# Reordering the epilogue of the gated cross-attention kernel so that scores, attention, softmax and the first head's output projection interleave, with smaller reorderings at the end of the prologue and in the tail

A Trainium2 kernel in raw Bass, reviewed for correctness before it was run.

## The reference

~~~python
import numpy as np
import jax
import jax.numpy as jnp
def _softmax(x, axis=-1):
    return jax.nn.softmax(x, axis=axis)
def _gelu(x):
    return jax.nn.gelu(x, approximate=True)
def _silu(x):
    return jax.nn.silu(x)
def _sigmoid(x):
    return jax.nn.sigmoid(x)
def _layernorm(x, axis=-1, eps=1e-05):
    m = jnp.mean(x, axis=axis, keepdims=True)
    v = jnp.var(x, axis=axis, keepdims=True)
    return (x - m) / jnp.sqrt(v + eps)
def _scatter_add(tgt, idx, src, axis=0):
    return tgt.at[idx].add(src)
def _segment_sum(src, seg, n):
    return jax.ops.segment_sum(src, seg, n)
kernel_name = 'mk_flamingo_gated_d1_seqx_r8_16f9f3'
def setup_inputs(seed: int=0):
    np.random.seed(seed)
    _w = jnp.asarray
    def _rec_inputs():
        import jax
        import jax.numpy as jnp
        _rk = jax.random.key(seed)
        x = 7.22e-05 + 1 * jax.random.normal(jax.random.fold_in(_rk, 1), (8, 128, 512), jnp.float32)
        _lenS = 128 - jax.random.randint(jax.random.fold_in(_rk, 7), (8,), 0, max(1, 128 // 4) + 1, jnp.int32)
        _lenS2 = 128 - jax.random.randint(jax.random.fold_in(_rk, 8), (8,), 0, max(1, 128 // 4) + 1, jnp.int32)
        _ctx_4096P = jax.random.normal(jax.random.fold_in(_rk, 11), (8, 16, 512), jnp.float32)
        _ctx_4096c = jax.random.dirichlet(jax.random.fold_in(_rk, 511), 0.3 * jnp.ones((16,), jnp.float32), (8, 128))
        _ctx_4096t = jnp.einsum('bsk,bkd->bsd', _ctx_4096c, _ctx_4096P)
        _ctx_4096t = _ctx_4096t * jax.lax.rsqrt(jnp.mean(jnp.square(_ctx_4096t)) + 1e-12) * 0.953939
        ctx_4096 = 4.13588e-05 + 0.999923 * (_ctx_4096t + 0.3 * jax.random.normal(jax.random.fold_in(_rk, 611), (8, 128, 512), jnp.float32))
        _validS = jnp.arange(128)[None, :] < _lenS[:, None]
        _validS2 = jnp.arange(128)[None, :] < _lenS2[:, None]
        _causal = jnp.tril(jnp.ones((128, 128), dtype=bool))
        mask_BxSxS2_bk0 = jnp.logical_not(jnp.broadcast_to(_validS2[:, None, :], (8, 128, 128)))
        _g = jax.random.normal(jax.random.fold_in(_rk, 9001), (2, 1), jnp.float32)
        _g = jnp.sign(_g) * jnp.maximum(jnp.abs(_g), 1.0) + (_g == 0) * 1.0
        g_xattn = _g[0]
        g_ffn = _g[1]
        return (x, ctx_4096, mask_BxSxS2_bk0, g_xattn, g_ffn)
    x, ctx_4096, mask_BxSxS2_bk0, g_xattn, g_ffn = _rec_inputs()
    def _L0_xattn_setup():
        import jax, jax.numpy as jnp
        import numpy as np
        B, LQ, LK, D, H, DH = (2, 128, 128, 512, 32, 128)
        EPS = 1e-05
        def _rmsnorm(x, weight):
            var = jnp.mean(jnp.square(x), axis=-1, keepdims=True)
            return x * jax.lax.rsqrt(var + EPS) * weight
        key = jax.random.key(seed)
        ks = jax.random.split(key, 8)
        scale = 0.02
        return {'hidden_states': jax.random.normal(ks[0], (B, LQ, D), jnp.float32), 'key_value_states': jax.random.normal(ks[1], (B, LK, D), jnp.float32), 'attention_mask': jax.random.randint(ks[2], (B, LQ, LK), 0, 2) > 0, 'position_bias': jax.random.normal(ks[3], (H, LQ, LK), jnp.float32), 'ln_weight': jnp.ones((D,), jnp.float32), 'w_q': jax.random.normal(ks[4], (H * DH, D), jnp.float32) * scale, 'w_k': jax.random.normal(ks[5], (H * DH, D), jnp.float32) * scale, 'w_v': jax.random.normal(ks[6], (H * DH, D), jnp.float32) * scale, 'w_out': jax.random.normal(ks[7], (D, H * DH), jnp.float32) * scale}
    _L0_xattn_all = _L0_xattn_setup()
    _L0_xattn_in = {k: v for k, v in _L0_xattn_all.items() if k in ('position_bias', 'ln_weight', 'w_q', 'w_k', 'w_v', 'w_out')}
    del _L0_xattn_all
    def _L0_ffn_setup():
        import jax, jax.numpy as jnp
        import numpy as np
        def _simulate_fp8_e4m3(w):
            return w.astype(jnp.float8_e4m3fn).astype(jnp.float32)
        key = jax.random.key(seed)
        k_x, k_w, k_s, k_b = jax.random.split(key, 4)
        B, S, D_in, D_out = (4, 256, 512, 512)
        x = jax.random.normal(k_x, (B, S, D_in), dtype=jnp.bfloat16)
        w_real = jax.random.normal(k_w, (D_out, D_in), dtype=jnp.float32) * 0.02
        weight_scale = jnp.array([0.001], dtype=jnp.float32)
        weight = _simulate_fp8_e4m3(w_real / weight_scale)
        bias = jax.random.normal(k_b, (D_out,), dtype=jnp.float32) * 0.02
        return {'x': x, 'weight': weight, 'weight_scale': weight_scale, 'bias': bias}
    _L0_ffn_all = _L0_ffn_setup()
    _L0_ffn_in = {k: v for k, v in _L0_ffn_all.items() if k in ('weight', 'weight_scale', 'bias')}
    del _L0_ffn_all
    return {'x': x, 'ctx_4096': ctx_4096, 'mask_BxSxS2_bk0': mask_BxSxS2_bk0, 'g_xattn': g_xattn, 'g_ffn': g_ffn, 'L0_xattn_position_bias': _L0_xattn_in['position_bias'], 'L0_xattn_ln_weight': _L0_xattn_in['ln_weight'], 'L0_xattn_w_q': _L0_xattn_in['w_q'], 'L0_xattn_w_k': _L0_xattn_in['w_k'], 'L0_xattn_w_v': _L0_xattn_in['w_v'], 'L0_xattn_w_out': _L0_xattn_in['w_out'], 'L0_ffn_weight': _L0_ffn_in['weight'], 'L0_ffn_weight_scale': _L0_ffn_in['weight_scale'], 'L0_ffn_bias': _L0_ffn_in['bias']}
def reference(x, ctx_4096, mask_BxSxS2_bk0, g_xattn, g_ffn, L0_xattn_position_bias, L0_xattn_ln_weight, L0_xattn_w_q, L0_xattn_w_k, L0_xattn_w_v, L0_xattn_w_out, L0_ffn_weight, L0_ffn_weight_scale, L0_ffn_bias):
    import jax
    import jax.numpy as jnp
    def _L0_xattn_ref(hidden_states, key_value_states, attention_mask, position_bias, ln_weight, w_q, w_k, w_v, w_out):
        import jax, jax.numpy as jnp
        import numpy as np
        B, LQ, LK, D, H, DH = (2, 128, 128, 512, 32, 128)
        EPS = 1e-05
        def _rmsnorm(x, weight):
            var = jnp.mean(jnp.square(x), axis=-1, keepdims=True)
            return x * jax.lax.rsqrt(var + EPS) * weight
        x = _rmsnorm(hidden_states, ln_weight)
        b, lq, _ = x.shape
        lk = key_value_states.shape[1]
        h_q = (x @ w_q.T).reshape(b, lq, H, DH)
        h_k = (key_value_states @ w_k.T).reshape(b, lk, H, DH)
        h_v = (key_value_states @ w_v.T).reshape(b, lk, H, DH)
        score = jnp.einsum('bqhd,bkhd->bhqk', h_q, h_k)
        score = score + position_bias[None]
        m = attention_mask[:, None]
        score = jnp.where(m, score, -jnp.inf)
        score = jax.nn.softmax(score, axis=-1)
        score = jnp.where(m, score, 0.0)
        attn = jnp.einsum('bhqk,bkhd->bqhd', score, h_v).reshape(b, lq, H * DH)
        out = attn @ w_out.T
        return hidden_states + out
    def _L0_ffn_ref(x, weight, weight_scale, bias):
        import jax, jax.numpy as jnp
        import numpy as np
        def _simulate_fp8_e4m3(w):
            return w.astype(jnp.float8_e4m3fn).astype(jnp.float32)
        out_dtype = x.dtype
        w_deq = (weight * weight_scale).astype(out_dtype)
        out = jnp.einsum('bsi,oi->bso', x, w_deq)
        out = out + bias.astype(out_dtype)
        return out.astype(out_dtype)
    x = x + jnp.tanh(g_xattn[0]) * _L0_xattn_ref(_layernorm(x, axis=-1), ctx_4096, mask_BxSxS2_bk0, L0_xattn_position_bias, L0_xattn_ln_weight, L0_xattn_w_q, L0_xattn_w_k, L0_xattn_w_v, L0_xattn_w_out)
    x = x + jnp.tanh(g_ffn[0]) * _L0_ffn_ref(_layernorm(x, axis=-1), L0_ffn_weight, L0_ffn_weight_scale, L0_ffn_bias)
    return x
_drawn_inputs = setup_inputs
def setup_inputs(seed=0):
    import zlib
    import numpy as np
    out = dict(_drawn_inputs(seed))
    spreads = {'L0_xattn_ln_weight': (1.0, 0.544)}
    factors = {'L0_ffn_bias': 5.963}
    for name, (base, spread) in spreads.items():
        noise = np.random.default_rng([zlib.crc32(name.encode()), seed]).standard_normal(out[name].shape)
        drawn = base * np.exp(spread * noise) if base else spread * noise
        out[name] = jnp.asarray(drawn.astype(out[name].dtype))
    for name, factor in factors.items():
        out[name] = (out[name] * factor).astype(out[name].dtype)
    return out
~~~

## The kernel before

This version passed the check below.

Parts that the change does not touch are left out, as marked.

~~~python
from contextlib import ExitStack
import concourse.bass as bass
from concourse import mybir
ALU = mybir.AluOpType
ACT = mybir.ActivationFunctionType
F32 = mybir.dt.float32
F32R = mybir.dt.float32r
BF16 = mybir.dt.bfloat16
U8 = mybir.dt.uint8
P = 128
BANKS = 8
EPS = 1e-5
MASKED = -3e38
LEAST_MAX = 1e38
LEAST_SUM = 1e-30
UNSPLIT = ("S", "A", "O", "EO", "F")
class Part:
    def __init__(self, steps, first_step, first_split):
        self.steps = steps
        self.first_step = first_step
        self.first_split = first_split
        self.index = {step: n for n, step in enumerate(steps)}
# ... lines 23 to 32 left out
def flamingo_layer(nc, x, ctx_rows, mask, g_xattn, g_ffn, pos_bias, ln_weight, w_q, w_k, w_v, w_out,
                   w_ffn, w_ffn_scale, ffn_bias, out):
    B, L, D = x.shape
    HD = w_q.shape[0]
    H = HD // P
    C = D // P
    PAIRS = H // 2
    LOOPS = PAIRS - 1
    HB = B // 2
    assert L == P and D == 4 * P and HB * P == 512
    def quarters(kind, s):
        return [(kind, s, j) for j in range(B // 2)]
    PROLOGUE = ([("CT", b) for b in range(B)] + [("K", 0, 0), ("K", 0, 1), ("V", 0), ("V", 1), ("V", 2)]
                 + [("XT", b) for b in range(B)]
                + [("Q", 0, 0), ("Q", 0, 1)] + quarters("S", 0) + [("V", 3)])
    SECOND_HEAD = [("K", 1, 0), ("Q", 1, 0), ("Q", 1, 1), ("PT", 0, 0), ("PT", 0, 1), ("K", 1, 1)]
    BODY = (SECOND_HEAD + quarters("A", 0) + quarters("S", 1)
            + [("Q", 0, 0), ("Q", 0, 1), ("K", 0, 0), ("PT", 1, 0), ("K", 0, 1), ("PT", 1, 1)]
            + [("A", 1, 0), ("A", 1, 1), ("S", 0, 0), ("S", 0, 1), ("A", 1, 2), ("A", 1, 3),
               ("S", 0, 2), ("S", 0, 3)]
            + [("V", j) for j in range(B // 2)] + [("O", b) for b in range(B)])
    TAIL = [("O", 0), ("O", 1), ("O", 2), ("O", 3), ("O", 4), ("YT", 0), ("O", 5), ("YT", 1), ("F", 0),
            ("O", 6), ("YT", 2), ("F", 1), ("O", 7), ("YT", 3), ("F", 2), ("YT", 4), ("F", 3),
            ("YT", 5), ("F", 4), ("YT", 6), ("F", 5), ("YT", 7), ("F", 6), ("F", 7)]
    EPILOGUE = (SECOND_HEAD + [("TF", 0), ("TF", 1)] + quarters("A", 0) + quarters("S", 1)
                + [("TF", 2), ("TF", 3)] + [("EO", b) for b in range(6)] + [("PT", 1, 0), ("PT", 1, 1), ("EO", 6)]
                + quarters("A", 1) + [("EO", 7)] + TAIL)
    PROLOGUE_UNITS = [("TK", 0), ("TV", 0), ("TV", 1), ("TQ", 0), ("TK", 1), ("TQ", 1)]
    BODY_UNITS = [("TV", 0), ("TV", 1), ("TO", 0), ("TO", 1), ("TQ", 0), ("TK", 0), ("TK", 1), ("TQ", 1)]
    EPILOGUE_UNITS = [("TO", 0), ("TO", 1)]
    assert len(BODY) % BANKS == 0
    pro = Part(PROLOGUE, 0, 0)
    body = Part(BODY, len(PROLOGUE), pro.splits[-1])
    epi = Part(EPILOGUE, len(PROLOGUE) + LOOPS * len(BODY), pro.splits[-1] + LOOPS * body.splits[-1])
    pro_units = Part(PROLOGUE_UNITS, 0, 0)
    body_units = Part(BODY_UNITS, len(PROLOGUE_UNITS), 0)
    epi_units = Part(EPILOGUE_UNITS, len(PROLOGUE_UNITS) + LOOPS * len(BODY_UNITS), 0)
    with ExitStack() as stack:
        def sb(name, shape, dtype):
            return stack.enter_context(nc.sbuf_tensor(name, shape, dtype))
        def sem(name):
            return stack.enter_context(nc.semaphore(name))
        banks = [stack.enter_context(nc.psum_tensor(f"bank{k}", [P, 512], F32)) for k in range(BANKS)]
        def halves(name, shape):
            whole = sb(name, [P, 2] + shape[1:], F32R)
            return whole[:, 0], whole[:, 1]
        ctxT = halves("ctxT", [P, C, B * P])
        xT = halves("xT", [P, C, B * P])
        wqT = halves("wqT", [P, C, P])
        wkT = halves("wkT", [P, C, P])
        wvT = halves("wvT", [P, C, 2 * P])
        woT = halves("woT", [P, 2, D])
        qkT_whole = sb("qkT", [P, 2, 2, B * P], F32R)
        qkT = (qkT_whole[:, 0], qkT_whole[:, 1])
        v = halves("v", [P, B, 2 * P])
        pT_whole = sb("pT", [P, 2, B, P], F32R)
        pT = (pT_whole[:, 0], pT_whole[:, 1])
        attnT = halves("attnT", [P, 2, B * P])
        wfT = tuple(t[:, :, 0:D] for t in xT)
        acc = sb("acc", [P, B, D], F32)
# ... lines 93 to 158 left out
        attn_hi_ready = sem("attn_hi_ready")
        attn_ready = sem("attn_ready")
        score_half_ready = sem("score_half_ready")
        max_found = sem("max_found")
# ... lines 163 to 173 left out
        x_used = sem("x_used")
        wf_scaled = sem("wf_scaled")
        gated_bias_ready = sem("gated_bias_ready")
        norm_ready = sem("norm_ready")
# ... lines 178 to 184 left out
        def target(part, step):
# ... lines 186 to 188 left out
            if kind in ("CT", "XT", "YT"):
                dst = xT if kind == "XT" else ctxT
                return [t[:, :, n * P:(n + 1) * P] for t in dst] + [four]
            if kind == "TF":
                return [t[:, :, n * P:(n + 1) * P] for t in wfT] + [four]
            if kind == "V":
                return [t[:, 2 * n:2 * n + 2, :] for t in v] + [bank.rearrange("p (b n) -> p b n", b=2)]
            half = step[2]
            if kind in ("Q", "K"):
                row = 0 if kind == "Q" else 1
                return [t[:, row, half * 512:(half + 1) * 512] for t in qkT] + [bank]
            assert kind == "PT"
            return [t[:, half * HB:(half + 1) * HB, :] for t in pT] + [four]
        def weight_unit(units, unit):
# ... lines 203 to 208 left out
            if kind == "TV":
                return source, flat, *[t[:, :, s * P:(s + 1) * P] for t in wvT]
            return source, flat, *(wqT if kind == "TQ" else wkT)
        def blocks(part, step):
            bank = banks[part.bank(step)][:, :].rearrange("p (b t n) -> p b t n", b=2, t=2)
# ... lines 214 to 279 left out
            sp.dma_start(raw[:, 6:8, :], x[6:8].rearrange("b p d -> p b d")).then_inc(x_again_landed[2], 16)
            for b in range(B):
                sp.wait_ge(evacuated, epi.done(("F", b)))
                sp.dma_start(out[b], out_rows[b]).then_inc(out_landed, 16)
            sp.wait_ge(out_landed, 16 * B)
        @block.gpsimd
        def _(pool):
            nc.gpsimd.memset(ident[:, :], 0.0).then_inc(ident_zeroed, 1)
            pool.wait_ge(ident_zeroed, 1)
            nc.gpsimd.affine_select(out=ident[:, :], in_=ident[:, :], compare_op=ALU.not_equal, fill=1.0,
                                    base=0, pattern=[[-1, P]], channel_multiplier=1).then_inc(ident_ready, 1)
            def add_bias_and_mask(s, landed, scores_read):
                pool.wait_ge(pos_landed, landed)
                pool.wait_ge(evacuated, scores_read)
                nc.gpsimd.tensor_tensor(biases, mask_add[:, :, :],
                                        pos[:, s, :].unsqueeze(1).to_broadcast([P, B, P]),
                                        ALU.add).then_inc(bias_ready, 1)
            def normalize_probs(head):
                for half in range(2):
                    pool.wait_ge(recips_ready, 2 * head + half + 1)
                    part = probs[:, half * HB:(half + 1) * HB, :]
                    factor = recips[:, half * HB:(half + 1) * HB].unsqueeze(2).to_broadcast([P, HB, P])
                    nc.gpsimd.tensor_tensor(part, part, factor, ALU.mult).then_inc(probs_ready, 1)
            def weight_lo(units, unit, i=0):
                _, flat, hi, lo = weight_unit(units, unit)
                pool.wait_ge(w_hi_ready, units.done(unit, i))
                nc.gpsimd.tensor_tensor(lo, flat, hi.bitcast(F32), ALU.subtract).then_inc(w_ready, 1)
            def attention_lo(head, s):
                for j in range(B // 2):
                    hi, lo = attn_slot(s, j)
                    pool.wait_ge(attn_hi_ready, 4 * head + j + 1)
                    nc.gpsimd.tensor_tensor(lo, attn_sum[:, j, :, :], hi.bitcast(F32),
                                            ALU.subtract).then_inc(attn_ready, 1)
            for unit in (("TK", 0), ("TV", 0), ("TV", 1), ("TQ", 0)):
                weight_lo(pro_units, unit)
            pool.wait_ge(mask_ready, 1)
            pool.wait_ge(bank_full, pro.done(("CT", 7)))
            add_bias_and_mask(0, 16, pro.done(("CT", 0)))
            weight_lo(pro_units, ("TK", 1))
            weight_lo(pro_units, ("TQ", 1))
            normalize_probs(0)
            with pool.Fori(0, LOOPS) as i:
                for unit in (("TV", 0), ("TV", 1), ("TO", 0), ("TO", 1)):
                    weight_lo(body_units, unit, i)
                weight_lo(body_units, ("TQ", 0), i)
                add_bias_and_mask(1, 16 * i + 16, body.first_step + i * len(BODY))
                weight_lo(body_units, ("TK", 0), i)
                attention_lo(2 * i, 0)
                normalize_probs(2 * i + 1)
                add_bias_and_mask(0, 16 * i + 32, body.done(("S", 1, 3), i))
                attention_lo(2 * i + 1, 1)
                normalize_probs(2 * i + 2)
                weight_lo(body_units, ("TK", 1), i)
                weight_lo(body_units, ("TQ", 1), i)
            weight_lo(epi_units, ("TO", 0))
            weight_lo(epi_units, ("TO", 1))
            add_bias_and_mask(1, 16 * PAIRS, epi.first_step)
            pool.wait_ge(scale_landed, 16)
            for h in range(2):
                pool.wait_ge(wf_landed[h], 16)
                nc.gpsimd.tensor_tensor(wf_raw[:, 2 * h:2 * h + 2, :], wf_raw[:, 2 * h:2 * h + 2, :],
                                        scale_col[:, 0:1].unsqueeze(2).to_broadcast([P, 2, D]),
                                        ALU.mult).then_inc(wf_scaled, 1)
            attention_lo(H - 2, 0)
            normalize_probs(H - 1)
            attention_lo(H - 1, 1)
            pool.wait_ge(tanh_ready, 1)
            pool.wait_ge(bias_landed, 16)
            nc.gpsimd.tensor_tensor(bias_row[:, :], bias_row[:, :],
                                    tanhs[:, 1:2].to_broadcast([P, D]), ALU.mult).then_inc(gated_bias_ready, 1)
            pool.wait_ge(gated_bias_ready, 1)
            for b in range(B):
                pool.wait_ge(evacuated, epi.done(("O", b)))
                nc.gpsimd.tensor_tensor(out_rows[b], acc[:, b, :], bias_row[:, :],
                                        ALU.add).then_inc(out_base_ready, 1)
        @block.scalar
        def _(act):
            act.wait_ge(ident_ready, 1)
            nc.scalar.activation(sqrt_dummy[:, :], ident[:, 0:1], ACT.Sqrt)
            def split_hi(part, step, i=0):
                hi, _, bank = target(part, step)
                act.wait_ge(bank_full, part.done(step, i))
                nc.scalar.activation(hi, bank, ACT.Copy).then_inc(hi_ready, 1)
            def weight_hi(units, unit, last_use=None, i=0):
# ... lines 364 to 367 left out
                nc.scalar.activation(hi, flat, ACT.Copy).then_inc(w_hi_ready, 1)
            def attention_part(part, s, j, i):
                step = ("A", s, j)
                if j >= 2:
                    act.wait_ge(evacuated, part.done(("A", s, j - 2), i))
                act.wait_ge(bank_full, part.done(step, i))
                nc.scalar.activation(attn_part[:, j % 2, :, :], blocks(part, step)[1],
                                     ACT.Copy).then_inc(attn_part_ready, 1)
            def attention_hi(part, s, j, i):
                act.wait_ge(evacuated, part.done(("A", s, j), i))
                nc.scalar.activation(attn_slot(s, j)[0], attn_sum[:, j, :, :],
                                     ACT.Copy).then_inc(attn_hi_ready, 1)
            def attention(part, s, i, between=None):
                attention_part(part, s, 0, i)
                for j in range(1, B // 2):
                    attention_part(part, s, j, i)
                    if j == 1 and between:
                        between()
                    attention_hi(part, s, j - 1, i)
                attention_hi(part, s, B // 2 - 1, i)
            def exps(head):
                for half in range(2):
                    act.wait_ge(max_ready, 2 * head + half + 1)
                    for b in range(half * HB, (half + 1) * HB):
                        last = nc.scalar.activation(probs[:, b, :], probs[:, b, :], ACT.Exp,
                                                    bias=neg_max[:, b:b + 1], accum_out=sums[:, b:b + 1])
                    last.then_inc(exps_ready, 1)
            def normalize_x(b):
                act.wait_ge(x_norm_ready, b // HB + 1)
                nc.scalar.activation(acc[:, b, :], acc[:, b, :], ACT.Identity,
                                     scale=rstd[:, b:b + 1], bias=shift[:, b:b + 1]).then_inc(x_normalized, 1)
            def sqrts(half):
                cols = slice(half * HB, (half + 1) * HB)
                act.wait_ge(var_ready, 2 * half + 1)
                nc.scalar.activation(std[:, cols], var_eps[:, cols], ACT.Sqrt).then_inc(std_ready, 1)
                act.wait_ge(var_ready, 2 * half + 2)
                nc.scalar.activation(rms[:, cols], hvar[:, cols], ACT.Sqrt).then_inc(std_ready, 1)
            for b in range(B):
                split_hi(pro, ("CT", b))
# ... lines 407 to 417 left out
            normalize_x(2)
            normalize_x(3)
            split_hi(pro, ("V", 1))
            split_hi(pro, ("V", 2))
            split_hi(pro, ("XT", 0))
            normalize_x(4)
            split_hi(pro, ("XT", 1))
            normalize_x(5)
            split_hi(pro, ("XT", 2))
            normalize_x(6)
            weight_hi(pro_units, ("TQ", 0))
            split_hi(pro, ("XT", 3))
            normalize_x(7)
            for b in range(4, B):
                split_hi(pro, ("XT", b))
            weight_hi(pro_units, ("TK", 1), pro.done(("K", 0, 1)))
            split_hi(pro, ("Q", 0, 0))
            weight_hi(pro_units, ("TQ", 1), pro.done(("Q", 0, 1)))
            split_hi(pro, ("Q", 0, 1))
            act.wait_ge(gates_landed, 32)
            nc.scalar.activation(tanhs[:, :], gates[:, :], ACT.Tanh).then_inc(tanh_ready, 1)
            split_hi(pro, ("V", 3))
            exps(0)
            with act.Fori(0, LOOPS) as i:
                before = body.first_step + i * len(BODY)
                weight_hi(body_units, ("TV", 0), before - B, i)
                weight_hi(body_units, ("TV", 1), before - B, i)
                split_hi(body, ("K", 1, 0), i)
                weight_hi(body_units, ("TO", 0), before, i)
                split_hi(body, ("Q", 1, 0), i)
                weight_hi(body_units, ("TO", 1), before, i)
                for step in (("Q", 1, 1), ("PT", 0, 0), ("PT", 0, 1)):
                    split_hi(body, step, i)
                weight_hi(body_units, ("TQ", 0), body.done(("Q", 1, 1), i), i)
                split_hi(body, ("K", 1, 1), i)
                attention(body, 0, i, lambda: weight_hi(body_units, ("TK", 0), body.done(("K", 1, 1), i), i))
                exps(2 * i + 1)
                for step in (("Q", 0, 0), ("Q", 0, 1), ("K", 0, 0), ("PT", 1, 0), ("K", 0, 1), ("PT", 1, 1)):
                    split_hi(body, step, i)
                attention(body, 1, i)
                exps(2 * i + 2)
                for j in range(3):
                    split_hi(body, ("V", j), i)
                weight_hi(body_units, ("TK", 1), body.done(("K", 0, 1), i), i)
                split_hi(body, ("V", 3), i)
                weight_hi(body_units, ("TQ", 1), body.done(("Q", 0, 1), i), i)
            weight_hi(epi_units, ("TO", 0), epi.first_step)
            split_hi(epi, ("K", 1, 0))
            weight_hi(epi_units, ("TO", 1), epi.first_step)
            for step in (("Q", 1, 0), ("Q", 1, 1), ("PT", 0, 0), ("PT", 0, 1), ("K", 1, 1)):
                split_hi(epi, step)
            split_hi(epi, ("TF", 0))
            split_hi(epi, ("TF", 1))
            attention(epi, 0, 0)
            split_hi(epi, ("TF", 2))
            split_hi(epi, ("TF", 3))
            exps(H - 1)
            split_hi(epi, ("PT", 1, 0))
            split_hi(epi, ("PT", 1, 1))
            attention(epi, 1, 0)
            def tail_std(b):
                act.wait_ge(var_ready, 5 + b)
                nc.scalar.activation(std[:, b:b + 1], var_eps[:, b:b + 1], ACT.Sqrt).then_inc(std_ready, 1)
            def tail_rows(b):
                act.wait_ge(norm_ready, b + 1)
                nc.scalar.activation(rows[:, b % 2, :], acc[:, b, :], ACT.Identity,
                                     scale=rstd[:, b:b + 1], bias=shift[:, b:b + 1]).then_inc(y_ready, 1)
            for b in range(2):
                tail_std(b)
                tail_rows(b)
            for b in range(B):
                split_hi(epi, ("YT", b))
                if b + 2 < B:
                    tail_std(b + 2)
                    tail_rows(b + 2)
        @block.tensor
        def _(pe):
# ... lines 495 to 508 left out
            def project(part, step, i, *operands):
                kind, _, half = step
                w, rows_T = (wqT, xT) if kind == "Q" else (wkT, ctxT)
                pe.wait_ge(evacuated, part.fillable(step, *operands, i=i))
                products(banks[part.bank(step)][:, :],
# ... lines 514 to 524 left out
            def two_pass(bank, stationary, moving):
                nc.tensor.matmul(bank, stationary[0], moving, start=True, stop=False)
                return nc.tensor.matmul(bank, stationary[1], moving, start=False, stop=True)
            def scores(part, s, j, i, *operands):
                step = ("S", s, j)
                pe.wait_ge(evacuated, part.fillable(step, *operands, i=i))
# ... lines 531 to 534 left out
                last.then_inc(bank_full, 1)
            def transpose_probs(part, s, half, i, head):
                step = ("PT", s, half)
                pe.wait_ge(evacuated, part.fillable(step, i=i))
                pe.wait_ge(probs_ready, 2 * head + half + 1)
                transpose_chunks(banks[part.bank(step)],
                                 lambda c: probs[:, half * HB + c, :], HB).then_inc(bank_full, 1)
            def attend(part, s, j, i):
                step = ("A", s, j)
                near = [("PT", s, j // 2)] if part.index[step] - part.index[("PT", s, j // 2)] < BANKS else []
                pe.wait_ge(evacuated, part.fillable(step, *near, i=i))
                for b in (2 * j, 2 * j + 1):
# ... lines 547 to 549 left out
                last.then_inc(bank_full, 1)
            def project_out(part, step, heads, i, *operands):
                b = step[1]
                pe.wait_ge(evacuated, part.fillable(step, *operands, i=i))
# ... lines 554 to 570 left out
            for step in PROLOGUE[PROLOGUE.index(("V", 0)):PROLOGUE.index(("Q", 0, 0))]:
                if step[0] == "V":
                    values(pro, step[1], 0)
                else:
                    transpose_x(step[1])
            pe.wait_ge(w_ready, pro_units.done(("TQ", 0)))
            project(pro, ("Q", 0, 0), 0, ("XT", 3))
            project(pro, ("Q", 0, 1), 0, ("XT", 7))
            for j in range(B // 2):
                scores(pro, 0, j, 0, ("Q", 0, j // 2))
            values(pro, 3, 0)
            with pe.Fori(0, LOOPS) as i:
# ... lines 583 to 590 left out
                for j in range(B // 2):
                    attend(body, 0, j, i)
                for j in range(B // 2):
                    scores(body, 1, j, i, *([("K", 1, 1)] if j == 2 else []))
                pe.wait_ge(w_ready, body_units.done(("TQ", 0), i))
                project(body, ("Q", 0, 0), i)
# ... lines 597 to 601 left out
                transpose_probs(body, 1, 1, i, 2 * i + 1)
                attend(body, 1, 0, i)
                attend(body, 1, 1, i)
                scores(body, 0, 0, i, ("K", 0, 0))
                scores(body, 0, 1, i)
                attend(body, 1, 2, i)
                attend(body, 1, 3, i)
                scores(body, 0, 2, i, ("K", 0, 1))
                scores(body, 0, 3, i)
                for j in range(B // 2):
                    values(body, j, i)
                for b in range(B):
                    if b % 2 == 0:
                        pe.wait_ge(attn_ready, 4 * (2 * i + 1) + b // 2 + 1)
                    project_out(body, ("O", b), (0, 1), i)
            pe.wait_ge(w_ready, epi_units.first_step)
            project(epi, ("K", 1, 0), 0)
            project(epi, ("Q", 1, 0), 0)
            project(epi, ("Q", 1, 1), 0)
            transpose_probs(epi, 0, 0, 0, H - 2)
            transpose_probs(epi, 0, 1, 0, H - 2)
            project(epi, ("K", 1, 1), 0)
            def transpose_ffn(j):
                pe.wait_ge(evacuated, epi.fillable(("TF", j)))
                transpose_chunks(banks[epi.bank(("TF", j))],
                                 lambda c: wf_raw[:, j, c * P:(c + 1) * P]).then_inc(bank_full, 1)
            for j in range(2):
                pe.wait_ge(wf_scaled, 1)
                transpose_ffn(j)
            for j in range(B // 2):
                attend(epi, 0, j, 0)
            for j in range(B // 2):
                scores(epi, 1, j, 0, *([("K", 1, 1)] if j == 2 else []))
            pe.wait_ge(wf_scaled, 2)
            for j in range(2, C):
                transpose_ffn(j)
            pe.wait_ge(w_ready, epi_units.done(("TO", 1)))
            pe.wait_ge(attn_ready, 4 * (H - 1))
            for b in range(6):
                project_out(epi, ("EO", b), (0,), 0)
            transpose_probs(epi, 1, 0, 0, H - 1)
            transpose_probs(epi, 1, 1, 0, H - 1)
            project_out(epi, ("EO", 6), (0,), 0)
            for j in range(B // 2):
                attend(epi, 1, j, 0)
            project_out(epi, ("EO", 7), (0,), 0)
            for kind, b in TAIL:
                step = (kind, b)
                if kind == "O":
                    pe.wait_ge(attn_ready, 4 * (H - 1) + b // 2 + 1)
                    project_out(epi, step, (1,), 0)
                elif kind == "YT":
                    pe.wait_ge(evacuated, epi.fillable(step))
                    pe.wait_ge(y_ready, b + 1)
                    transpose_chunks(banks[epi.bank(step)],
                                     lambda c: rows[:, b % 2, c * P:(c + 1) * P]).then_inc(bank_full, 1)
                else:
                    pe.wait_ge(evacuated, epi.fillable(step, ("YT", b)))
                    products(banks[epi.bank(step)][:, :],
                             [(both(ctxT, lambda t: t[:, c, b * P:(b + 1) * P]),
                               both(wfT, lambda t: t[:, c, :])) for c in range(C)]).then_inc(bank_full, 1)
        @block.vector
        def _(dve):
# ... lines 665 to 673 left out
            def transpose_weights(units, unit, landed, i=0):
# ... lines 675 to 678 left out
                nc.vector.transpose(flat, source).then_inc(w_transposed, 1)
            def score_steps(part, s, i, head):
                dve.wait_ge(bias_ready, head + 1)
                def add_second(j):
                    dve.wait_ge(bank_full, part.done(("S", s, j), i))
                    nc.vector.tensor_tensor(probs[:, 2 * j:2 * j + 2, :], blocks(part, ("S", s, j))[1],
                                            biases[:, 2 * j:2 * j + 2, :], ALU.add).then_inc(score_half_ready, 1)
                def add_first(j):
                    dve.wait_ge(score_half_ready, 4 * head + j + 1)
                    nc.vector.tensor_tensor(probs[:, 2 * j:2 * j + 2, :], blocks(part, ("S", s, j))[0],
                                            probs[:, 2 * j:2 * j + 2, :], ALU.add).then_inc(evacuated, 1)
                def maximum(half):
                    cols = slice(half * HB, (half + 1) * HB)
                    dve.wait_ge(evacuated, part.done(("S", s, 2 * half + 1), i))
                    nc.vector.tensor_reduce(found_max[:, cols], probs[:, cols, :], mybir.AxisListType.X,
                                            ALU.max, negate=True).then_inc(max_found, 1)
                    dve.wait_ge(max_found, 2 * head + half + 1)
                    nc.vector.tensor_scalar_min(neg_max[:, cols], found_max[:, cols],
                                                LEAST_MAX).then_inc(max_ready, 1)
                def add_half(half):
                    add_second(2 * half)
                    add_second(2 * half + 1)
                    add_first(2 * half)
                    add_first(2 * half + 1)
                return add_half, maximum
            def sum_attention(part, s, j, i, head):
                if s == 1:
                    dve.wait_ge(attn_ready, 4 * head - 4 + j + 1)
                dve.wait_ge(attn_part_ready, 4 * head + j + 1)
                nc.vector.tensor_tensor(attn_sum[:, j, :, :], blocks(part, ("A", s, j))[0],
                                        attn_part[:, j % 2, :, :], ALU.add).then_inc(evacuated, 1)
            def invert_sums(head, half):
                cols = slice(half * HB, (half + 1) * HB)
                dve.wait_ge(exps_ready, 2 * head + half + 1)
                nc.vector.tensor_scalar_max(safe_sums[:, cols], sums[:, cols], LEAST_SUM).then_inc(sums_safe, 1)
                dve.wait_ge(sums_safe, 2 * head + half + 1)
                nc.vector.reciprocal(recips[:, cols], safe_sums[:, cols]).then_inc(recips_ready, 1)
            def accumulate(part, step, i=0):
# ... lines 717 to 792 left out
            split_lo(pro, ("XT", 4))
            weigh_rows(6)
            split_lo(pro, ("XT", 5))
            weigh_rows(7)
            dve.wait_ge(mask_landed, 16)
            nc.vector.tensor_scalar(mask_add[:, :, :], mask_u8[:, :, :], -MASKED, MASKED,
                                    ALU.mult, ALU.add).then_inc(mask_ready, 1)
            split_lo(pro, ("XT", 6))
            split_lo(pro, ("XT", 7))
            transpose_weights(pro_units, ("TK", 1), 64)
            split_lo(pro, ("Q", 0, 0))
            transpose_weights(pro_units, ("TQ", 1), 64)
            split_lo(pro, ("Q", 0, 1))
            add_half, maximum = score_steps(pro, 0, 0, 0)
            for half in range(2):
                add_half(half)
                maximum(half)
            split_lo(pro, ("V", 3))
            invert_sums(0, 0)
            invert_sums(0, 1)
            with dve.Fori(0, LOOPS) as i:
                transpose_weights(body_units, ("TV", 0), 64 * i + 128, i)
                transpose_weights(body_units, ("TV", 1), 64 * i + 128, i)
                split_lo(body, ("K", 1, 0), i)
                transpose_weights(body_units, ("TO", 0), 128 * i + 128, i)
                split_lo(body, ("Q", 1, 0), i)
                transpose_weights(body_units, ("TO", 1), 128 * i + 128, i)
                for step in (("Q", 1, 1), ("PT", 0, 0), ("PT", 0, 1)):
                    split_lo(body, step, i)
                transpose_weights(body_units, ("TQ", 0), 64 * i + 128, i)
                split_lo(body, ("K", 1, 1), i)
                transpose_weights(body_units, ("TK", 0), 64 * i + 128, i)
                for j in range(B // 2):
                    sum_attention(body, 0, j, i, 2 * i)
                add_half, maximum = score_steps(body, 1, i, 2 * i + 1)
                for half in range(2):
                    add_half(half)
                    maximum(half)
                invert_sums(2 * i + 1, 0)
                invert_sums(2 * i + 1, 1)
                for step in (("Q", 0, 0), ("Q", 0, 1), ("K", 0, 0), ("PT", 1, 0), ("K", 0, 1), ("PT", 1, 1)):
                    split_lo(body, step, i)
                add_half, maximum = score_steps(body, 0, i, 2 * i + 2)
                sum_attention(body, 1, 0, i, 2 * i + 1)
                sum_attention(body, 1, 1, i, 2 * i + 1)
                add_half(0)
                sum_attention(body, 1, 2, i, 2 * i + 1)
                sum_attention(body, 1, 3, i, 2 * i + 1)
                maximum(0)
                add_half(1)
                maximum(1)
                invert_sums(2 * i + 2, 0)
                invert_sums(2 * i + 2, 1)
                for j in range(3):
                    split_lo(body, ("V", j), i)
# ... lines 848 to 855 left out
            dve.wait_ge(tanh_ready, 1)
            dve.wait_ge(evacuated, epi.first_step)
            dve.wait_ge(x_again_landed[0], 16)
            for b in range(4):
                start_x1(b)
            transpose_weights(epi_units, ("TO", 0), 128 * PAIRS)
            split_lo(epi, ("K", 1, 0))
            transpose_weights(epi_units, ("TO", 1), 128 * PAIRS)
            dve.wait_ge(x_again_landed[1], 16)
            start_x1(4)
            start_x1(5)
            for step in (("Q", 1, 0), ("Q", 1, 1), ("PT", 0, 0), ("PT", 0, 1)):
                split_lo(epi, step)
            dve.wait_ge(x_again_landed[2], 16)
            start_x1(6)
            start_x1(7)
            split_lo(epi, ("K", 1, 1))
            split_lo(epi, ("TF", 0))
            split_lo(epi, ("TF", 1))
            for j in range(B // 2):
                sum_attention(epi, 0, j, 0, H - 2)
            add_half, maximum = score_steps(epi, 1, 0, H - 1)
            for half in range(2):
                add_half(half)
                maximum(half)
            def add_gated(step):
                b = step[1]
                dve.wait_ge(bank_full, epi.done(step))
                if step == ("O", b):
                    dve.wait_ge(evacuated, epi.done(("EO", b)))
                else:
                    dve.wait_ge(x_used, b + 1)
                nc.vector.scalar_tensor_tensor(out=acc[:, b, :], in0=banks[epi.bank(step)][:, :],
                                               scalar=tanhs[:, 0:1], in1=acc[:, b, :],
                                               op0=ALU.mult, op1=ALU.add).then_inc(evacuated, 1)
            split_lo(epi, ("TF", 2))
            split_lo(epi, ("TF", 3))
            invert_sums(H - 1, 0)
            add_gated(("EO", 0))
            invert_sums(H - 1, 1)
            add_gated(("EO", 1))
            add_gated(("EO", 2))
            for b in range(3, 6):
                add_gated(("EO", b))
            split_lo(epi, ("PT", 1, 0))
            split_lo(epi, ("PT", 1, 1))
            add_gated(("EO", 6))
            for j in range(B // 2):
                sum_attention(epi, 1, j, 0, H - 1)
            add_gated(("EO", 7))
            def tail_stats(b):
                dve.wait_ge(evacuated, epi.done(("O", b)))
                chained(nc.vector.bn_stats(stats[:, b, :], acc[:, b, :]))
                chained(nc.vector.bn_aggr(mean_var[:, b, :], stats[:, b, :]))
                nc.vector.tensor_scalar_add(var_eps[:, b:b + 1], mean_var[:, b, 1:2], EPS).then_inc(var_ready, 1)
            def tail_norm(b):
                dve.wait_ge(std_ready, 5 + b)
                chained(nc.vector.reciprocal(rstd[:, b:b + 1], std[:, b:b + 1]))
                nc.vector.scalar_tensor_tensor(out=shift[:, b:b + 1], in0=mean_var[:, b, 0:1], scalar=-1.0,
                                               in1=rstd[:, b:b + 1], op0=ALU.mult,
                                               op1=ALU.mult).then_inc(norm_ready, 1)
            def finish(b):
                step = ("F", b)
                dve.wait_ge(out_base_ready, b + 1)
                dve.wait_ge(bank_full, epi.done(step))
                nc.vector.scalar_tensor_tensor(out=out_rows[b], in0=banks[epi.bank(step)][:, :],
                                               scalar=tanhs[:, 1:2], in1=out_rows[b],
                                               op0=ALU.mult, op1=ALU.add).then_inc(evacuated, 1)
            for step in TAIL:
                if step[0] == "O":
                    add_gated(step)
                elif step[0] == "YT":
                    split_lo(epi, step)
                else:
                    finish(step[1])
                if step in (("O", 0), ("O", 1)):
                    tail_stats(step[1])
                if step in (("O", 1), ("O", 2)):
                    tail_norm(step[1] - 1)
                if step[0] == "YT" and step[1] + 2 < B:
                    tail_stats(step[1] + 2)
                    tail_norm(step[1] + 2)
_INS = ['x', 'ctx_4096', 'mask_BxSxS2_bk0', 'g_xattn', 'g_ffn', 'L0_xattn_position_bias',
        'L0_xattn_ln_weight', 'L0_xattn_w_q', 'L0_xattn_w_k', 'L0_xattn_w_v', 'L0_xattn_w_out',
        'L0_ffn_weight', 'L0_ffn_weight_scale', 'L0_ffn_bias']
def kernel(**inputs):
    import numpy as _np
    import concourse.bacc as _bacc
    from concourse import mybir as _mybir
    from concourse.bass_utils import run_bass_kernel_spmd as _run
    nc = _bacc.Bacc("TRN2", target_bir_lowering=False, num_devices=1)
    arrays, args = {}, []
    for name in _INS:
        a = _np.ascontiguousarray(inputs[name])
        arrays[f"in_{name}"] = a
        args.append(nc.dram_tensor(f"in_{name}", a.shape, _mybir.dt.from_np(a.dtype), kind="ExternalInput").ap())
    shape = _np.shape(inputs['x'])
    args.append(nc.dram_tensor("out_0", shape, _mybir.dt.float32, kind="ExternalOutput").ap())
# ... lines 954 to 957 left out
~~~

## The change

The change shortens the last, unlooped stretch of the kernel. The second head's scores are issued before the first head's attention and interleaved with it in pairs, so that softmax on the Scalar and GpSimd engines overlaps tensor-engine work. The FFN weight transposes and the first head's output projections then fill the time while the probabilities are normalised, with a finer wait per pair of batches. At the end of the prologue the exponentials and reciprocals go ahead of the last value split, and in the tail each row's normalisation follows its statistics at once.

~~~diff
--- before.py
+++ after.py
@@ -53,11 +53,12 @@
             + [("V", j) for j in range(B // 2)] + [("O", b) for b in range(B)])
     TAIL = [("O", 0), ("O", 1), ("O", 2), ("O", 3), ("O", 4), ("YT", 0), ("O", 5), ("YT", 1), ("F", 0),
             ("O", 6), ("YT", 2), ("F", 1), ("O", 7), ("YT", 3), ("F", 2), ("YT", 4), ("F", 3),
             ("YT", 5), ("F", 4), ("YT", 6), ("F", 5), ("YT", 7), ("F", 6), ("F", 7)]
-    EPILOGUE = (SECOND_HEAD + [("TF", 0), ("TF", 1)] + quarters("A", 0) + quarters("S", 1)
-                + [("TF", 2), ("TF", 3)] + [("EO", b) for b in range(6)] + [("PT", 1, 0), ("PT", 1, 1), ("EO", 6)]
-                + quarters("A", 1) + [("EO", 7)] + TAIL)
+    EPILOGUE = (SECOND_HEAD + [("S", 1, 0), ("S", 1, 1), ("A", 0, 0), ("A", 0, 1),
+                                ("S", 1, 2), ("S", 1, 3), ("A", 0, 2), ("A", 0, 3)]
+                + [("TF", j) for j in range(C)] + [("EO", b) for b in range(4)] + [("PT", 1, 0), ("EO", 4),
+                ("EO", 5), ("PT", 1, 1), ("EO", 6), ("EO", 7)] + quarters("A", 1) + TAIL)
     PROLOGUE_UNITS = [("TK", 0), ("TV", 0), ("TV", 1), ("TQ", 0), ("TK", 1), ("TQ", 1)]
     BODY_UNITS = [("TV", 0), ("TV", 1), ("TO", 0), ("TO", 1), ("TQ", 0), ("TK", 0), ("TK", 1), ("TQ", 1)]
     EPILOGUE_UNITS = [("TO", 0), ("TO", 1)]
     assert len(BODY) % BANKS == 0
@@ -293,20 +294,20 @@
                 pool.wait_ge(evacuated, scores_read)
                 nc.gpsimd.tensor_tensor(biases, mask_add[:, :, :],
                                         pos[:, s, :].unsqueeze(1).to_broadcast([P, B, P]),
                                         ALU.add).then_inc(bias_ready, 1)
-            def normalize_probs(head):
-                for half in range(2):
+            def normalize_probs(head, halves=(0, 1)):
+                for half in halves:
                     pool.wait_ge(recips_ready, 2 * head + half + 1)
                     part = probs[:, half * HB:(half + 1) * HB, :]
                     factor = recips[:, half * HB:(half + 1) * HB].unsqueeze(2).to_broadcast([P, HB, P])
                     nc.gpsimd.tensor_tensor(part, part, factor, ALU.mult).then_inc(probs_ready, 1)
             def weight_lo(units, unit, i=0):
                 _, flat, hi, lo = weight_unit(units, unit)
                 pool.wait_ge(w_hi_ready, units.done(unit, i))
                 nc.gpsimd.tensor_tensor(lo, flat, hi.bitcast(F32), ALU.subtract).then_inc(w_ready, 1)
-            def attention_lo(head, s):
-                for j in range(B // 2):
+            def attention_lo(head, s, quarters=range(B // 2)):
+                for j in quarters:
                     hi, lo = attn_slot(s, j)
                     pool.wait_ge(attn_hi_ready, 4 * head + j + 1)
                     nc.gpsimd.tensor_tensor(lo, attn_sum[:, j, :, :], hi.bitcast(F32),
                                             ALU.subtract).then_inc(attn_ready, 1)
@@ -339,10 +340,12 @@
                 pool.wait_ge(wf_landed[h], 16)
                 nc.gpsimd.tensor_tensor(wf_raw[:, 2 * h:2 * h + 2, :], wf_raw[:, 2 * h:2 * h + 2, :],
                                         scale_col[:, 0:1].unsqueeze(2).to_broadcast([P, 2, D]),
                                         ALU.mult).then_inc(wf_scaled, 1)
-            attention_lo(H - 2, 0)
-            normalize_probs(H - 1)
+            attention_lo(H - 2, 0, [0, 1])
+            normalize_probs(H - 1, [0])
+            normalize_probs(H - 1, [1])
+            attention_lo(H - 2, 0, [2, 3])
             attention_lo(H - 1, 1)
             pool.wait_ge(tanh_ready, 1)
             pool.wait_ge(bias_landed, 16)
             nc.gpsimd.tensor_tensor(bias_row[:, :], bias_row[:, :],
@@ -384,10 +387,10 @@
                     if j == 1 and between:
                         between()
                     attention_hi(part, s, j - 1, i)
                 attention_hi(part, s, B // 2 - 1, i)
-            def exps(head):
-                for half in range(2):
+            def exps(head, halves=(0, 1)):
+                for half in halves:
                     act.wait_ge(max_ready, 2 * head + half + 1)
                     for b in range(half * HB, (half + 1) * HB):
                         last = nc.scalar.activation(probs[:, b, :], probs[:, b, :], ACT.Exp,
                                                     bias=neg_max[:, b:b + 1], accum_out=sums[:, b:b + 1])
@@ -431,14 +434,14 @@
             for b in range(4, B):
                 split_hi(pro, ("XT", b))
             weight_hi(pro_units, ("TK", 1), pro.done(("K", 0, 1)))
             split_hi(pro, ("Q", 0, 0))
+            split_hi(pro, ("Q", 0, 1))
             weight_hi(pro_units, ("TQ", 1), pro.done(("Q", 0, 1)))
-            split_hi(pro, ("Q", 0, 1))
             act.wait_ge(gates_landed, 32)
             nc.scalar.activation(tanhs[:, :], gates[:, :], ACT.Tanh).then_inc(tanh_ready, 1)
+            exps(0)
             split_hi(pro, ("V", 3))
-            exps(0)
             with act.Fori(0, LOOPS) as i:
                 before = body.first_step + i * len(BODY)
                 weight_hi(body_units, ("TV", 0), before - B, i)
                 weight_hi(body_units, ("TV", 1), before - B, i)
@@ -465,14 +468,20 @@
             split_hi(epi, ("K", 1, 0))
             weight_hi(epi_units, ("TO", 1), epi.first_step)
             for step in (("Q", 1, 0), ("Q", 1, 1), ("PT", 0, 0), ("PT", 0, 1), ("K", 1, 1)):
                 split_hi(epi, step)
-            split_hi(epi, ("TF", 0))
-            split_hi(epi, ("TF", 1))
-            attention(epi, 0, 0)
-            split_hi(epi, ("TF", 2))
-            split_hi(epi, ("TF", 3))
-            exps(H - 1)
+            attention_part(epi, 0, 0, 0)
+            attention_part(epi, 0, 1, 0)
+            attention_hi(epi, 0, 0, 0)
+            attention_hi(epi, 0, 1, 0)
+            exps(H - 1, [0])
+            attention_part(epi, 0, 2, 0)
+            attention_part(epi, 0, 3, 0)
+            exps(H - 1, [1])
+            attention_hi(epi, 0, 2, 0)
+            attention_hi(epi, 0, 3, 0)
+            for j in range(C):
+                split_hi(epi, ("TF", j))
             split_hi(epi, ("PT", 1, 0))
             split_hi(epi, ("PT", 1, 1))
             attention(epi, 1, 0)
             def tail_std(b):
@@ -624,28 +633,28 @@
             def transpose_ffn(j):
                 pe.wait_ge(evacuated, epi.fillable(("TF", j)))
                 transpose_chunks(banks[epi.bank(("TF", j))],
                                  lambda c: wf_raw[:, j, c * P:(c + 1) * P]).then_inc(bank_full, 1)
-            for j in range(2):
-                pe.wait_ge(wf_scaled, 1)
+            for j in (0, 2):
+                scores(epi, 1, j, 0, *([("K", 1, 1)] if j == 2 else []))
+                scores(epi, 1, j + 1, 0)
+                attend(epi, 0, j, 0)
+                attend(epi, 0, j + 1, 0)
+            for j in range(C):
+                pe.wait_ge(wf_scaled, j // 2 + 1)
                 transpose_ffn(j)
-            for j in range(B // 2):
-                attend(epi, 0, j, 0)
-            for j in range(B // 2):
-                scores(epi, 1, j, 0, *([("K", 1, 1)] if j == 2 else []))
-            pe.wait_ge(wf_scaled, 2)
-            for j in range(2, C):
-                transpose_ffn(j)
+            def first_head_out(*batches):
+                for b in batches:
+                    pe.wait_ge(attn_ready, 4 * (H - 2) + b // 2 + 1)
+                    project_out(epi, ("EO", b), (0,), 0)
             pe.wait_ge(w_ready, epi_units.done(("TO", 1)))
-            pe.wait_ge(attn_ready, 4 * (H - 1))
-            for b in range(6):
-                project_out(epi, ("EO", b), (0,), 0)
+            first_head_out(0, 1, 2, 3)
             transpose_probs(epi, 1, 0, 0, H - 1)
+            first_head_out(4, 5)
             transpose_probs(epi, 1, 1, 0, H - 1)
-            project_out(epi, ("EO", 6), (0,), 0)
+            first_head_out(6, 7)
             for j in range(B // 2):
                 attend(epi, 1, j, 0)
-            project_out(epi, ("EO", 7), (0,), 0)
             for kind, b in TAIL:
                 step = (kind, b)
                 if kind == "O":
                     pe.wait_ge(attn_ready, 4 * (H - 1) + b // 2 + 1)
@@ -806,11 +815,11 @@
             add_half, maximum = score_steps(pro, 0, 0, 0)
             for half in range(2):
                 add_half(half)
                 maximum(half)
-            split_lo(pro, ("V", 3))
             invert_sums(0, 0)
             invert_sums(0, 1)
+            split_lo(pro, ("V", 3))
             with dve.Fori(0, LOOPS) as i:
                 transpose_weights(body_units, ("TV", 0), 64 * i + 128, i)
                 transpose_weights(body_units, ("TV", 1), 64 * i + 128, i)
                 split_lo(body, ("K", 1, 0), i)
@@ -869,16 +878,21 @@
             dve.wait_ge(x_again_landed[2], 16)
             start_x1(6)
             start_x1(7)
             split_lo(epi, ("K", 1, 1))
-            split_lo(epi, ("TF", 0))
-            split_lo(epi, ("TF", 1))
-            for j in range(B // 2):
-                sum_attention(epi, 0, j, 0, H - 2)
             add_half, maximum = score_steps(epi, 1, 0, H - 1)
-            for half in range(2):
-                add_half(half)
-                maximum(half)
+            add_half(0)
+            sum_attention(epi, 0, 0, 0, H - 2)
+            sum_attention(epi, 0, 1, 0, H - 2)
+            maximum(0)
+            add_half(1)
+            maximum(1)
+            sum_attention(epi, 0, 2, 0, H - 2)
+            sum_attention(epi, 0, 3, 0, H - 2)
+            invert_sums(H - 1, 0)
+            invert_sums(H - 1, 1)
+            for j in range(C):
+                split_lo(epi, ("TF", j))
             def add_gated(step):
                 b = step[1]
                 dve.wait_ge(bank_full, epi.done(step))
                 if step == ("O", b):
@@ -887,23 +901,18 @@
                     dve.wait_ge(x_used, b + 1)
                 nc.vector.scalar_tensor_tensor(out=acc[:, b, :], in0=banks[epi.bank(step)][:, :],
                                                scalar=tanhs[:, 0:1], in1=acc[:, b, :],
                                                op0=ALU.mult, op1=ALU.add).then_inc(evacuated, 1)
-            split_lo(epi, ("TF", 2))
-            split_lo(epi, ("TF", 3))
-            invert_sums(H - 1, 0)
-            add_gated(("EO", 0))
-            invert_sums(H - 1, 1)
-            add_gated(("EO", 1))
-            add_gated(("EO", 2))
-            for b in range(3, 6):
+            for b in range(4):
                 add_gated(("EO", b))
             split_lo(epi, ("PT", 1, 0))
+            add_gated(("EO", 4))
+            add_gated(("EO", 5))
             split_lo(epi, ("PT", 1, 1))
             add_gated(("EO", 6))
+            add_gated(("EO", 7))
             for j in range(B // 2):
                 sum_attention(epi, 1, j, 0, H - 1)
-            add_gated(("EO", 7))
             def tail_stats(b):
                 dve.wait_ge(evacuated, epi.done(("O", b)))
                 chained(nc.vector.bn_stats(stats[:, b, :], acc[:, b, :]))
                 chained(nc.vector.bn_aggr(mean_var[:, b, :], stats[:, b, :]))
@@ -929,10 +938,9 @@
                 else:
                     finish(step[1])
                 if step in (("O", 0), ("O", 1)):
                     tail_stats(step[1])
-                if step in (("O", 1), ("O", 2)):
-                    tail_norm(step[1] - 1)
+                    tail_norm(step[1])
                 if step[0] == "YT" and step[1] + 2 < B:
                     tail_stats(step[1] + 2)
                     tail_norm(step[1] + 2)
 _INS = ['x', 'ctx_4096', 'mask_BxSxS2_bk0', 'g_xattn', 'g_ffn', 'L0_xattn_position_bias',
~~~

## The check

The check is the build for the chip, then a run in the instruction-level simulator with its race detector on. The run must end, and the outputs must be finite and agree with the reference within bounds. The ways it can end:

A. it passes
B. a data race: two accesses to the same memory (SBUF, PSUM or DRAM) that nothing orders, a PSUM bank conflict among them
C. a semaphore race: a wait that different increments can meet, or an increment or clear that is not ordered with a wait and can change what the wait sees
D. deadlock or hang: instructions wait on each other for ever, whether the build finds the cycle, the simulator stops, or the run times out
E. NaN or inf turns up in an output or on the way
F. wrong values: finite, but they differ from the reference by more than the check allows
G. a read of memory that was never written or still holds another tile's data, or an access out of bounds
H. the build refuses the kernel: no space, an operand or instruction that the hardware rules do not allow, or a check of the builder such as low-precision accumulation
I. the chip stops the program with an error

## The review, before the run

The design rests on one counter. DVE increments `evacuated` once per step, in list order, and PE waits on it through `part.fillable(step, *operands)`. The body of `fillable` is not shown. Its uses fit the larger of "the step eight places earlier is evacuated" and "the named operands are evacuated". A moved step therefore changes which operands the bank wait covers.

**Order of steps: safe.** The new `EPILOGUE` reads six SECOND_HEAD steps, S10 S11 A00 A01 S12 S13 A02 A03, TF0-3, EO0-3, PT10, EO4, EO5, PT11, EO6, EO7, A10-A13, TAIL. PE and DVE issue exactly this order. ACT's splits (K, Q, Q, PT, PT, K, TF0-3, PT10, PT11, YT) match too. The part before TAIL still has 32 steps.

**Operands of the moved attention: safe.** A00 is at index 8 and PT00 at 3, so `near` names it. A02 is at 12 and PT01 at 4, so the distance is exactly 8 and the bank wait covers it. A10-A13 lie within 8 of their PT and name it.

**Operands of the moved scores: the doubtful place.** The prologue has 8+2+3+8+2+4+1 = 28 steps and the body has 40, so the epilogue starts at step 628.
- S10 is now at index 6. Its call is `scores(epi, 1, j, 0, *([("K", 1, 1)] if j == 2 else []))` with j = 0, so it names no operand.
- Its wait is `evacuated >= 628 + 7 - 8 = 627`, a body step.
- It reads half 0 of `qkT`, which K10 (index 0) and Q10 (index 1) fill. Those are complete only at 629 and 630.
- S11 at index 7 waits for 628 and reads the same half.

Before the change S10 was at index 12, so the bank wait reached index 4 and covered K10, Q10 and Q11. In the body S10 is at index 10 and the wait reaches Q11. The prologue, where the distance is short, names `("Q", 0, j // 2)`. The new call kept the old operand list at a distance where it no longer suffices.

Other PE waits between Q10's projection and S10 do not help:
- K11 waits for 626.
- PT00 and PT01 wait on `probs_ready` 61 and 62. Pool's last loop trip supplies these, from reciprocals that DVE made before the epilogue.
- `w_ready` is waited for only up to `epi_units.first_step`.

So ACT's `split_hi` writes to `qkT` hi, and DVE's `split_lo` writes to lo, are unordered with PE's reads. Engines run independently unless a semaphore joins them (Trainium skill, "Trainium Architecture — The Big Picture"). Q11, two PTs and K11 may give enough time in practice, but they order nothing. S12 names K11 and is safe.

**Probabilities and softmax: safe.** DVE overwrites `probs` after `bank_full` for S10, which follows both PTs on PE. `exps(H - 1, [0])` waits for `max_ready` 63, and `[1]` waits for 64. Pool waits for `recips_ready` 63 and 64.

**Deadlock: none found.** ACT issues `attention_part` 2 and 3 before `exps(H - 1, [1])`, and DVE runs `maximum(1)` before summing A02. Pool's order lo0, lo1, norm0, norm1, lo2, lo3 meets PE's order EO0-3, PT10, EO4-5, PT11, EO6-7. `first_head_out` waits for `attn_ready` 121 to 124, which only Pool increments.

**Buffers: safe.** `attn_part` slot 0 is reused by A02 after the wait on A00's evacuation. `sum_attention(epi, 1, j)` waits for `attn_ready` 121+j before overwriting `attn_sum`. `wfT` overwrites `xT` after PE's last Q projection.

**Prologue: safe.** V3 is still the last split on both engines and precedes the loop's writes to `wvT`. Moving Q01's split ahead of `weight_hi(TQ, 1)` only makes ACT's order more relaxed.

**Tail: safe.** `tail_norm(0)` waits for `std_ready` 5, which ACT gives from `var_ready` 5 before `tail_rows(0)`. No cycle appears.

**Numerics and build:** the arithmetic and operand shapes are unchanged, and no buffer is added. Stale `qkT` would be finite data from the preceding head.

Least trust: the first two `scores` calls of the epilogue.

Chances: A 6%, B 86%, C 1%, D 2%, E 0.5%, F 3%, G 0.5%, H 0.5%, I 0.5%.

Forecast: B

## The result

The version failed with a data race.

~~~text
RaceCondition: Single-core race (core 0)
READ(qkT) without proper synchronization with prior op WRITE(qkT) which is Activation instruction #894, but this READ is only synchronized with Activation instructions through #892.
Prior Instruction I-763 : ACT Activation wait:S[bank_full]>=629 out=[dt.float32r@qkT_set+1024:[[4096, 128], [1, 512]]] in=[dt.float32@bank4_set:[[512, 128], [1, 512]], 0, 1, 0] func=ActivationFunctionType.Copy  update:S[hi_ready]++1
Current Instruction I-1698 :  PE Matmult wait:S[evacuated]>=627 out=[dt.float32@bank2_set:[[512, 128], [1, 256]]] in=[dt.float32r@qkT_set+1024:[[4096, 128], [2048, 2], [1, 128]], dt.float32r@qkT_set:[[4096, 128], [1, 128]]] start_tensor_calc=True stop_tensor_calc=False tile_size=(128, 128) tile_position=(0, 0) 
~~~

## The repair

A later version passed the same check. Against the failing version:

~~~diff
--- before.py
+++ after.py
@@ -629,19 +629,19 @@
             project(epi, ("Q", 1, 1), 0)
             transpose_probs(epi, 0, 0, 0, H - 2)
             transpose_probs(epi, 0, 1, 0, H - 2)
             project(epi, ("K", 1, 1), 0)
             def transpose_ffn(j):
                 pe.wait_ge(evacuated, epi.fillable(("TF", j)))
                 transpose_chunks(banks[epi.bank(("TF", j))],
                                  lambda c: wf_raw[:, j, c * P:(c + 1) * P]).then_inc(bank_full, 1)
             for j in (0, 2):
-                scores(epi, 1, j, 0, *([("K", 1, 1)] if j == 2 else []))
+                scores(epi, 1, j, 0, ("K", 1, 1) if j == 2 else ("Q", 1, 0))
                 scores(epi, 1, j + 1, 0)
                 attend(epi, 0, j, 0)
                 attend(epi, 0, j + 1, 0)
             for j in range(C):
                 pe.wait_ge(wf_scaled, j // 2 + 1)
                 transpose_ffn(j)
             def first_head_out(*batches):
                 for b in batches:
                     pe.wait_ge(attn_ready, 4 * (H - 2) + b // 2 + 1)
~~~

## Why

The fault is the pair of an unchanged operand list and a new place in the order. `EPILOGUE` now begins with the six steps of `SECOND_HEAD` and goes straight on to `("S", 1, 0)`. The call on the tensor engine is still `scores(epi, 1, j, 0, *([("K", 1, 1)] if j == 2 else []))`, so with `j` = 0 it names no operand.

**The numbers.** The prologue has 28 steps and the body 40, and `LOOPS` is 15, so the epilogue starts at step 628. S10 has index 6, which makes it step 634 counted from zero. Its bank is 634 mod 8 = 2, the `bank2_set` of the message. Without an operand, its wait asks only that the bank's previous user eight steps earlier is evacuated. That is 628 + 7 - 8 = 627, the `wait:S[evacuated]>=627` of the message. 627 is still a step of the last body trip.

**What it reads.** S10 reads half 0 of `qkT`: the K row as moving operand, hi and lo together, and the Q row as stationary operand. K10 at index 0 fills the K row and Q10 at index 1 the Q row. They count as evacuated at 629 and 630.

**The other side of the message.** The prior write has `wait:S[bank_full]>=629` and reads `bank4_set`. K10 is step 628, its count is 629 and its bank is 628 mod 8 = 4. The output `qkT_set+1024` is the K row. It is therefore ScalarE's `split_hi(epi, ("K", 1, 0))`.

The tool says the read is ordered only after Activation #892. In ScalarE's order the instructions before K10's split (#894) are `weight_hi(epi_units, ("TO", 0), ...)` and, before that, the last trip's `weight_hi(body_units, ("TQ", 1), ...)`. This fits PE's `pe.wait_ge(w_ready, epi_units.first_step)`, which reaches exactly the last TQ unit. The wait of 627 adds nothing later.

**Before the change** S10 stood at index 12. The same bank wait was then 633, which covered K10, Q10 and Q11 without naming them. The order was a by-product of distance, and the move took it away.

**The repair.** One line changes, to `scores(epi, 1, j, 0, ("K", 1, 1) if j == 2 else ("Q", 1, 0))`. For `j` = 0 the wait becomes 630. DVE raises `evacuated` in step order, so 630 covers K10 as well as Q10. S11 reads the same half (batches 2 and 3) and follows in PE's order, so it needs no operand of its own. S12 and S13 read half 1 and stay behind K11, whose count of 634 also covers Q11. This is a real semaphore wait on the data, so it cures the fault and does not merely quiet the checker.

Moving the first two FFN transposes and the first head's attention behind the scores is what brought S10 so close to K10 and Q10. Nothing printed ties the rest of the change to the failure: the reordered GpSimd and ScalarE work, `first_head_out`, the prologue and the tail. The repaired version keeps them all and passes.

**Not settled.** The bodies of `fillable` and `split_lo` are left out. The message and the passing repair support the reading given here but do not print them. The tool reported one write; that DVE's lo writes and Q10's writes were unordered too follows from the counts and was not run separately.

## On a chip

It could do harm on a chip: the Trainium skill's "Trainium Architecture — The Big Picture" says engines run independently unless a semaphore joins them, and calls unsynchronised access to one memory a real hazard. If PE reached S10 first, it would multiply with the preceding head's K or Q and give wrong scores with no error. How likely that is was not run. By the code, DVE's `split_lo` of K10 stands behind waits for the `x_again_landed[0]` DMA, four `start_x1` calls and a weight transpose, so a late split is conceivable.

## The review in hindsight

The review was right, and it named both the place and the access. The deciding step was to recount the index of the moved scores and put it into the bank wait: "Its wait is `evacuated >= 628 + 7 - 8 = 627`, a body step", against K10 and Q10 at 629 and 630. The tool printed that same 627.

The second useful step was to look for another order before concluding. The review went through K11's wait, `probs_ready` and `w_ready`, and found each too early. The tool's "only synchronized with Activation instructions through #892" agrees with the `w_ready` part of that.

The comparison with the prologue, which names `("Q", 0, j // 2)` at a short distance, also pointed at the form the repair took. No real flaw shows in the argument.

## What to carry to other kernels

Where a wait takes the larger of "the bank's previous user is done" and "the named operands are done", a step that names no operand gets from that wait only the order that its distance gives. When such a step moves closer to its producers, work out its new wait as a number and compare it with each producer's count. Then check whether any other wait on the same engine reaches those producers. Intervening work on the reading engine gives time, but no order unless one of its own waits reaches the producers.
